# A change to a kernel

A Trainium2 kernel in raw Bass. Each change is traced through the code before it is run; then its result is given, and at the end why.

## The inputs

From the reference program:

~~~python
kernel_name = 'mk_macaron_d1_jaxref_r8_55cd96'
~~~

The reference program's inputs, by name, type and shape:

~~~text
L0_attn_x: float32 [8, 512, 128]
L0_attn_w_qkv: float32 [3072, 128]
L0_attn_w_fproj: float32 [64, 32]
L0_attn_b_fproj: float32 [64]
L0_attn_w_out: float32 [128, 1024]
L0_attn_b_out: float32 [128]
L0_ffn_gate_w: float32 [8, 128]
L0_ffn_we_gate: float32 [8, 128, 128]
L0_ffn_we_up: float32 [8, 128, 128]
L0_ffn_we_down: float32 [8, 128, 128]
L0_ffn_ws_gate: float32 [256, 128]
L0_ffn_ws_up: float32 [256, 128]
L0_ffn_ws_down: float32 [128, 256]
~~~

## The kernel

This version passes the check below. Parts that the changes do not touch are left out, as marked.

~~~python
from contextlib import ExitStack
import concourse.bass as bass
from concourse import mybir
F32 = mybir.dt.float32
F32R = mybir.dt.float32r
BF16 = mybir.dt.bfloat16
I32 = mybir.dt.int32
ALU = mybir.AluOpType
ACT = mybir.ActivationFunctionType
AX = mybir.AxisListType
P = 128
B, T, D = 8, 512, 128
TT = T // P
HEADS, DH = 16, 64
INNER = HEADS * DH
PAIRS = HEADS // 2
NF = 32
E, NSH, TOPK = 8, 2, 2
GROUPS = NSH + E
# ... lines 20 to 26 left out
NEWTON = 3
LN_STAGES = 7 + 3 * NEWTON
CB = 2
CT = CB * TT
CHUNKS = B // CB
WINDOW = CB * GROUPS
HALF_E = E // 2
PART = 5
# ... lines 35 to 47 stand in the diff
    first = [(b, g) for gs in (shared, routed) for b in range(CB) for g in gs]
    return first + [(b, g) for b in range(CB, B) for g in range(GROUPS)]
# ... lines 50 to 53 left out
class Steps:
    def __init__(self, eng, sem, base=0):
        self.eng, self.sem, self.base, self.n = eng, sem, base, 0
    def mark(self, ins):
        ins.then_inc(self.sem, 1)
        self.n += 1
    def wait(self):
        self.eng.wait_ge(self.sem, self.base + self.n)
    def link(self, ins):
        self.mark(ins)
        self.wait()
def macaron(nc, x, w_gate_up, w_down, gate_t, w_qk, w_v, w_out, b_out, fproj, bproj,
            rope, fourier, consts, consts_b, codes, rows, out):
    with ExitStack() as ctx:
# ... lines 68 to 76 left out
        gate_hl = sb("gate_hl", [P, 2 * CB, GATE_ROWS], F32R)
# ... lines 78 to 85 left out
        ident = sb("ident", [P, P])
# ... lines 87 to 100 left out
        work = sb("work", [P, 3 * 4096])
# ... lines 102 to 108 left out
        o_t = sb("o_t", [P, 2, T])
        rec_all = sb("rec_all", [P, 2, T])
        small = sb("small", [P, 5, CT])
        mask_b = sb("mask_b", [P, CT, E], BF16)
        count_b = sb("count_b", [P, E], BF16)
        count = sb("count", [P, E])
        tile_n = sb("tile_n", [P, E])
        comb_w = sb("comb_w", [P, B * TT, E])
        comb_rows = sb("comb_rows", [P, P])[0:CT * E, :]
        qk_h = sb("qk_h", [P, SETS, QK, T], F32R)
        qk_l = sb("qk_l", [P, SETS, QK, T], F32R)
# ... lines 120 to 126 stand in the diff
        chosen = route_room[:, 5 * CT * E:7 * CT * E].rearrange("p (w t e) -> p w t e", w=TOPK, e=E)
        neg_max = sb("neg_max", [P, 2, P])
# ... lines 129 to 132 left out
        o_raw = sb("o_raw", [P, 2, T])
        den_rows = sb("den_rows", [P, T])
        den_c = sb("den_c", [P, 2, 2, 2])
        rec_c = sb("rec_c", [P, 2, 2, 2, 2])
# ... lines 137 to 144 stand in the diff
        banks = ctx.enter_context(nc.psum_tensor("banks", [P, 8, T], F32))
        bank = [banks[:, i, :] for i in range(8)]
        in_x, in_ffn, in_att, in_small = sem("in_x"), sem("in_ffn"), sem("in_att"), sem("in_small")
        in_first, in_fourier, in_x0, in_down = sem("in_first"), sem("in_fourier"), sem("in_x0"), sem("in_down")
        consts_ready = sem("consts_ready")
        w_hi_ready, w_lo_ready = sem("w_hi_ready"), sem("w_lo_ready")
        fenc_ps, fenc_ready = sem("fenc_ps"), sem("fenc_ready")
        dve_step = {ph: sem(f"dve_step_{ph}") for ph in ("setup", "f1", "att", "f2")}
        stored = sem("stored")
        block = ctx.enter_context(nc.Block())
        def setup_sync(sp):
            for b in range(CB):
                sp.dma_start(x_tok[:, b], x[b].rearrange("(t p) d -> p t d", p=P)).then_inc(in_x0, 16)
            sp.dma_start(ident[:], consts).then_inc(in_first, 16)
            sp.dma_start(gate_w[:], gate_t).then_inc(in_first, 16)
# ... lines 160 to 239 left out
        def norm_stage(steps, n, xb):
            if n == 0:
                steps.wait()
# ... lines 243 to 246 left out
            else:
                steps.wait()
                for t in range(TT):
                    last = nc.vector.tensor_scalar(xn[:, t, :], xb(t), mean[:, t:t + 1], rs[:, t:t + 1],
# ... lines 251 to 254 left out
        def layer_norm(steps, xb):
            for n in range(LN_STAGES):
                last = norm_stage(steps, n, xb)
            return last
        def ffn(tag, last, share_d, follow=None):
            s = {n: sem(f"{tag}_{n}") for n in (
                "normed", "xn_ready", "xn_first", "xt_ps", "x_hi_ready", "x_lo_ready", "logits_t", "logits_copied", "logits", "shifted", "exps", "masks", "pos",
                "routed", "turned", "rows_ready", "gate_ps", "up_ps", "silu", "weighted", "gated", "down", "y_copied", "yt_ps", "x_done")}
            listed = tuple(sem(f"{tag}_listed{c}") for c in range(CHUNKS))
# ... lines 264 to 281 stand in the diff
                return max(i for i in range(N) if UNITS[i][0] == b)
            def first_of(b):
# ... lines 284 to 286 left out
            def hid(i):
                return hid_first[i % len(hid_first)] if i < WINDOW else hid_later[i % len(hid_later)]
# ... lines 289 to 295 stand in the diff
                return qk_h[:, 0, b % CB] if in_sets(b) else x2_hi[:, b % CB]
            def xl(b):
                return qk_l[:, 0, b % CB] if in_sets(b) else x2_lo[:, b % CB]
# ... lines 299 to 309 stand in the diff
                        pe.wait_ge(s["xn_ready"], max(b, 1))
                    if b >= CB:
                        pe.wait_ge(s["x_lo_ready"], b)
                    at_least(pe, s["x_done"], turns_before(b))
                    for t in range(TT):
                        ins = nc.tensor.transpose(front_ps(b)[:, t * P:(t + 1) * P], xn2[b % CB][:, t, :], ident[:])
                    ins.then_inc(s["xt_ps"], 1)
                def logits_t(c):
# ... lines 318 to 336 stand in the diff
                        nc.tensor.matmul(to[:, (t + 1) * E:].rearrange("p (t e) -> p t e", e=E), ones_b[:],
                                         mask_b[:, t:t + 1, :].broadcast_to([P, CT - 1 - t, E]),
                                         start=False, stop=False)
                    ins = nc.tensor.matmul(to, before_b[:], mask_b[:].rearrange("p t e -> p (t e)"),
                                           start=False, stop=True)
                    ins.then_inc(s["pos"], 1)
# ... lines 343 to 349 stand in the diff
                    if not last and g == PART and b == 0:
                        pe.wait_ge(w_lo_ready, 3)
# ... lines 352 to 356 left out
                def down(i):
                    b, g = UNITS[i]
                    if g < NSH:
                        pe.wait_ge(s["gated"], i + 1)
                    else:
# ... lines 362 to 367 stand in the diff
                    pe.wait_ge(s["y_copied"], b + 1)
                    pe.wait_ge(s["x_lo_ready"], fronts_before(b))
                    pe.wait_ge(s["logits_copied"], logits_before(b))
# ... lines 371 to 376 left out
                def period(i):
# ... lines 378 to 386 left out
                    if c < CHUNKS and q == LOGITS_AT + 1:
                        turn_logits(c)
                    if c < CHUNKS and q == POSITIONS_AT:
# ... lines 390 to 398 stand in the diff
                        fourier_terms(pe, XT)
                    for n in range(N):
                        if DOWN_AT[n] == i:
# ... lines 402 to 416 stand in the diff
                for i in range(N + LAG + 2):
                    period(i)
            def fronts_before(b):
                return CB + sum(1 for i in range(DOWN_AT[last_of(b)] + 1) if batch_at(i, FRONT_AT) is not None)
            def logits_before(b):
                return 1 + sum(1 for i in range(DOWN_AT[last_of(b)] + 1) if chunk(i)[0] < CHUNKS and chunk(i)[1] == LOGITS_AT)
# ... lines 423 to 431 stand in the diff
                        n = b % CB * TT + t
                        ins = nc.scalar.activation(xn2[b % CB][:, t, :], x_tok[:, b, t, :], ACT.Identity,
                                                   scale=rs_c[:, n:n + 1], bias=shift_c[:, n:n + 1])
                    ins.then_inc(s["xn_ready"], 1)
                def x_high(b):
                    act.wait_ge(s["xt_ps"], b + 1)
                    nc.scalar.activation(xh(b), front_ps(b)[:], ACT.Copy).then_inc(s["x_hi_ready"], 1)
# ... lines 439 to 445 stand in the diff
                def copy_shares(c):
# ... lines 447 to 453 stand in the diff
                    nc.scalar.activation(act_g[:, i % 2, :], G[i % 2][:], ACT.Silu).then_inc(s["silu"], 1)
                def copy_y(b):
                    act.wait_ge(s["down"], last_of(b) + 1)
                    at_least(act, s["yt_ps"], b)
                    nc.scalar.activation(y_f, Y[b % 2][:], ACT.Copy, scale=0.5).then_inc(s["y_copied"], 1)
                def period(i):
# ... lines 460 to 470 left out
                    if c < CHUNKS and q == EXPS_AT:
                        exponentials(c)
                    if not last and i == FOURIER_AT:
# ... lines 474 to 496 stand in the diff
                per_tile = lambda ap: ap.unsqueeze(1).broadcast_to([P, CT, E])
                def norm(n, c):
                    if n == 0:
                        at_least(dve, s["xn_ready"], CB * c - 1)
                        for j in range(CT):
                            steps.mark(nc.vector.bn_stats(stats_c[:, j, :], x_tok[:, CB * c + j // TT, j % TT, :]))
                    elif n < LN_STAGES - 1:
                        norm_small(steps, n, CT)
                    else:
                        steps.wait()
# ... lines 507 to 522 stand in the diff
                        tt(shifted, others, per_e(top), ALU.subtract).then_inc(s["shifted"], 1)
                    elif n == 4:
                        dve.wait_ge(s["exps"], c + 1)
# ... lines 526 to 542 left out
                    elif n == 18:
                        tt(mask_b[:], chosen[:, 0], chosen[:, 1], ALU.add).then_inc(s["masks"], 1)
# ... lines 545 to 561 left out
                def x_low(b):
                    dve.wait_ge(s["x_hi_ready"], b + 1)
                    tt(xl(b), front_ps(b)[:], xh(b), ALU.subtract).then_inc(s["x_lo_ready"], 1)
                def gated(i):
# ... lines 566 to 568 left out
                    tt(hid(i), act_g[:, i % 2, :], U[i % 2][:], ALU.mult).then_inc(s["gated"], 1)
                def first_tokens():
                    dve.wait_ge(s["normed"], 1)
                    for t in range(TT):
                        n = TT + t
                        ins = ts(xn2[1][:, t, :], x_tok[:, 1, t, :], rs_c[:, n:n + 1], shift_c[:, n:n + 1], ALU.mult, ALU.add)
                    ins.then_inc(s["xn_first"], 1)
                def residual(b):
                    dve.wait_ge(s["yt_ps"], b + 1)
                    xb = x_tok[:, b].rearrange("p t d -> p (t d)")
                    tt(xb, XT[:], xb, ALU.add).then_inc(s["x_done"], 1)
                def period(i):
                    if i < N:
                        gated(i)
                    c, q = chunk(i)
                    if not last and i == REST_AT:
# ... lines 585 to 591 stand in the diff
                    if c < CHUNKS:
                        for n in NORM_AT.get(q, ()):
                            norm(n, c)
                        for n in ROUTE_AT.get(q, ()):
# ... lines 596 to 620 stand in the diff
                def weighted(i):
                    b, g = UNITS[i]
                    if (g - NSH) % HALF_E == 0:
                        pool.wait_ge(in_share[b % 2][(g - NSH) // HALF_E], 16 * (b // 2 + 1))
                    pool.wait_ge(s["gated"], i + 1)
# ... lines 626 to 632 stand in the diff
            def sync(sp):
                def share_out(c):
                    sp.wait_ge(s["rows_ready"], c + 1)
                    sp.dma_start(share_d[c].rearrange("b t e n -> (b t e) n"), comb_rows).then_inc(listed[c], 16)
                def share_in(b):
# ... lines 638 to 641 left out
                    elif not last and b == 1:
                        sp.wait_ge(w_lo_ready, 3)
                    for h in range(2):
                        of = share_d[c, b % CB, :, HALF_E * h:HALF_E * (h + 1), :].unsqueeze(0)
                        sp.dma_start(share[b % 2][:, h], of.broadcast_to([P, TT, HALF_E, P]))\
                          .then_inc(in_share[b % 2][h], 16)
# ... lines 648 to 658 stand in the diff
                        sp.wait_ge(s["down"], WINDOW)
                        attention_weights(sp)
                if last:
                    for b in range(B - 3, B):
                        store(b)
                    sp.wait_ge(stored, 16 * B)
            return dict(tensor=pe, scalar=act, vector=dve, gpsimd=pool, sync=sync, x_done=s["x_done"], s=s, units=N)
        def attention():
# ... lines 667 to 676 left out
            KQ, MT, XT = SA, SB[:, 0, 0:P], SB[:, 1, :]
            OWN = (slice(0, DH), slice(DH, P))
            Q, K = 0, 1
            N = B * PAIRS
            HALF = T // 2
            W_ALL = 3 + PAIRS + 2
# ... lines 683 to 689 stand in the diff
                    eng.wait_ge(sem_, n)
# ... lines 691 to 697 left out
            def qk_high(act, b):
                act.wait_ge(in_att, 16 * 6)
                pair = bass.ds(b, 1)
                nc.scalar.activation(qk_hi[:, pair], st_qk[:, pair], ACT.Copy).then_inc(w_hi_ready, 1)
            def qk_low(dve, b):
                dve.wait_ge(w_hi_ready, b + 4)
                pair = bass.ds(b, 1)
                nc.vector.tensor_tensor(qk_lo[:, pair], st_qk[:, pair], qk_hi[:, pair],
                                        ALU.subtract).then_inc(w_lo_ready, 1)
# ... lines 707 to 719 left out
            def early_norm(dve, n):
                norm_count.eng = dve
                last = norm_stage(norm_count, n, lambda t: x_tok[:, 0, t, :])
# ... lines 723 to 733 left out
            def early_dve(dve, k):
                if FILL_FROM <= k < FILL_FROM + 2 * PAIRS and k % 2 == 0:
                    qk_low(dve, (k - FILL_FROM) // 2)
                if k in (1, 2):
                    cols = slice((k - 1) * T, k * T)
                    dve.wait_ge(w_hi_ready, 3 + PAIRS + k)
                    nc.vector.tensor_tensor(v_lo[:, cols], st_v[:, cols], v_hi[:, cols],
                                            ALU.subtract).then_inc(w_lo_ready, 1)
                if k == 0:
                    dve.wait_ge(ffn1["x_done"], 1)
# ... lines 744 to 747 left out
                for at, part, done in ((EARLY_K, K, "early_roped"), (EARLY_Q, Q, "roped")):
                    if k == at:
                        dve.wait_ge(s["k_ps" if part == K else "qk_ps"], 1)
                        nc.vector.tensor_tensor(turn[:, 0, part], W, rope_t[:, 0, :], ALU.mult)
                        nc.vector.tensor_tensor(side[:, part], W, rope_t[:, 1, :], ALU.mult).then_inc(s[done], 1)
            def front(b, to):
                for t in range(TT):
                    ins = nc.tensor.transpose(to[:, t * P:(t + 1) * P], xn[:, t, :], ident[:])
                ins.then_inc(s["xt_ps"], 1)
# ... lines 757 to 761 left out
            def x_low(dve, b, of):
# ... lines 763 to 769 stand in the diff
                    if p == PERIODS[0]:
                        pe.wait_ge(w_lo_ready, W_ALL)
# ... lines 772 to 820 left out
                def apply_v(g, kt):
# ... lines 822 to 834 left out
                def denominators(g, p):
                    pe.wait_ge(s["v_ready"], min(p + 4, B * 2 * TT))
                    at_least(pe, s["den_copied"], g)
                    pe.wait_ge(s["first_sum"], g + 1)
                    for n, kt in enumerate((2, 3, 0)):
                        for h in range(2):
                            for a in range(2):
                                c, first = 32 * (2 * h + a), h * T + a * HALF
                                ins = nc.tensor.matmul(W[c:c + 32, 0:HALF], ones_f[:],
                                                       pt[:, g % 2, kt, first:first + HALF], start=(n == 0), stop=(n == 2))
                    ins.then_inc(s["den_ps"], 1)
                def project_out(g, p):
                    pe.wait_ge(s["o_ready"], g + 1)
                    pe.wait_ge(s["o_copied"], min(p, N))
                    at_least(pe, s["y_done"], g)
                    for t in range(TT):
                        ins = nc.tensor.matmul(O[:, t * P:(t + 1) * P], o_t[:, g % 2, t * P:(t + 1) * P],
                                               wo[:, g % PAIRS, :], start=True, stop=True)
                    ins.then_inc(s["y_ps"], 1)
                def period(p):
                    new, ahead, nxt, last = p + 3, p + 2, p + 1, p - 1
                    if exists(nxt):
                        maxima(nxt, 2)
                    if exists(p):
                        scores(p, 0)
# ... lines 860 to 870 stand in the diff
                        front(front_at(p), XT)
# ... lines 872 to 882 left out
                    if exists(ahead):
# ... lines 884 to 893 stand in the diff
                def values(p):
# ... lines 895 to 897 left out
                    nc.scalar.activation(v_all[:, t, half * T:(half + 1) * T], W, ACT.Copy).then_inc(s["v_ready"], 1)
                def exponentials(g, kt):
                    act.wait_ge(s["scores"], g * TT + kt + 1)
                    if kt == 0:
                        at_least(act, s["den_ps"], g - 1)
                    nc.scalar.activation(pt[:, g % 2, kt, :], S[kt].rearrange("p h q -> p (h q)"),
                                         ACT.Exp, scale=QSCALE).then_inc(s["probs"], 1)
                def high(g, part, summed, done):
                    act.wait_ge(summed, g + 1)
                    nc.scalar.activation(qk_h[:, g % SETS, part], turn[:, g % 2, part], ACT.Copy).then_inc(done, 1)
                def normalise_tokens(b):
                    act.wait_ge(s["norms"], 1)
                    act.wait_ge(s["xt_ps"], b)
# ... lines 911 to 915 left out
                def copy_o(g):
                    act.wait_ge(s["o_ps"], g + 1)
                    at_least(act, s["o_ready"], g - 1)
                    nc.scalar.activation(o_raw[:, g % 2], O, ACT.Copy).then_inc(s["o_copied"], 1)
                def copy_den(g):
                    act.wait_ge(s["den_ps"], g + 1)
                    at_least(act, s["den_out"], 16 * g)
                    nc.scalar.activation(den_rows[:, 0:HALF], W[:, 0:HALF], ACT.Copy).then_inc(s["den_copied"], 1)
                def period(p):
                    ahead, last = p + 2, p - 1
# ... lines 926 to 928 left out
                    if exists(ahead):
                        high(ahead, K, s["k_sum"], s["k_high"])
# ... lines 931 to 936 stand in the diff
                        values(p)
                    if exists(p):
                        exponentials(p, 2)
                        exponentials(p, 3)
                    if front_at(p + 1) is not None:
# ... lines 942 to 950 stand in the diff
                    dve.wait_ge(s["turned"], 64 * g)
                    for to, part in ((turn[:, g % 2], 0), (side[:], 1)):
# ... lines 953 to 967 left out
                def reciprocals(g):
                    dve.wait_ge(s["den_in"], 16 * (g + 1))
                    at_least(dve, s["rec_out"], 16 * (g - 1))
                    nc.vector.reciprocal(rec_c[:, g % 2], den_c[:]).then_inc(s["rec_ready"], 1)
                def residual(g):
                    dve.wait_ge(s["y_ps"], g + 1)
                    dve.wait_ge(s["bias_added"], g // PAIRS + 1)
                    xb = x_tok[:, g // PAIRS].rearrange("p t d -> p (t d)")
                    nc.vector.tensor_tensor(xb, O, xb, ALU.add).then_inc(s["y_done"], 1)
                    dve.wait_ge(s["y_done"], g + 1)
                steps = Steps(dve, dve_step["att"])
# ... lines 979 to 983 left out
                def small_steps(p, i):
# ... lines 985 to 987 left out
                    elif n == LN_STAGES - 2:
                        steps.wait()
                        nc.vector.scalar_tensor_tensor(shift_all[:], mean_all[:], -1.0, rs_all[:], ALU.mult,
                                                       ALU.mult).then_inc(s["norms"], 1)
                def norm(p, i):
                    if p in SMALL_AT:
                        small_steps(p, i)
                def period(p):
                    new, ahead, nxt, last = p + 3, p + 2, p + 1, p - 1
# ... lines 997 to 1004 left out
                    if exists(p - 2):
                        reciprocals(p - 2)
# ... lines 1007 to 1012 stand in the diff
                        rope(new)
                    norm(p, 3)
                    if exists(ahead):
                        maxima(ahead, 0)
# ... lines 1017 to 1026 stand in the diff
                    nc.gpsimd.tensor_tensor(turn[:, g % 2, part], turn[:, g % 2, part], fenc[:],
                                            ALU.add).then_inc(s["with_fourier"], 1)
                def turned_part(g, part, done, n):
                    pool.wait_ge(s["turned"], 64 * (g + 1))
                    pool.wait_ge(s["with_fourier"], 2 * g + n)
                    nc.gpsimd.tensor_tensor(turn[:, g % 2, part], turn[:, g % 2, part], side_turned[:, part],
                                            ALU.add).then_inc(done, 1)
                def low(g, part, high):
                    pool.wait_ge(high, g + 1)
                    return nc.gpsimd.tensor_tensor(qk_l[:, g % SETS, part], turn[:, g % 2, part], qk_h[:, g % SETS, part],
                                                   ALU.subtract)
                def first_sum(g):
                    pool.wait_ge(s["first_applied"], g + 1)
                    nc.gpsimd.tensor_tensor(pt[:, g % 2, 0, :], pt[:, g % 2, 0, :], pt[:, g % 2, 1, :],
                                            ALU.add).then_inc(s["first_sum"], 1)
                def normalise(g):
                    pool.wait_ge(rec_in[g % 2], 32 * (g // 2 + 1))
                    pool.wait_ge(s["o_copied"], g + 1)
                    at_least(pool, s["y_ps"], g - 1)
                    nc.gpsimd.tensor_tensor(o_t[:, g % 2], o_raw[:, g % 2], rec_all[:, g % 2],
                                            ALU.mult).then_inc(s["o_ready"], 1)
                def bias(b):
                    if b:
                        pool.wait_ge(s["xn_ready"], b)
                    nc.gpsimd.tensor_tensor(x_tok[:, b], x_tok[:, b], bo[:].unsqueeze(1).broadcast_to([P, TT, D]),
                                            ALU.add).then_inc(s["bias_added"], 1)
                def period(p):
                    new, ahead = p + 3, p + 2
# ... lines 1055 to 1061 left out
                    if exists(ahead):
                        low(ahead, K, s["k_high"])
                        low(ahead, Q, s["q_high"]).then_inc(s["low"], 1)
# ... lines 1065 to 1068 left out
                        fourier_part(new, Q, s["roped"], 2)
                pool.wait_ge(fenc_ready, 1)
# ... lines 1071 to 1077 stand in the diff
                    at_least(sp, s["q_sum"], g)
                    for h in range(2):
                        for a in range(2):
                            first = h * DH + a * half
                            sp.dma_start(side_turned[first:first + half],
                                         side[h * DH + 1 - a:(h + 1) * DH:2]).then_inc(s["turned"], 16)
                def reciprocals_out(g):
                    sp.wait_ge(s["rec_ready"], g + 1)
                    sp.dma_start(rec_d[g].rearrange("h (a p c) -> p h a c", a=2, p=P), rec_c[:, g % 2]).then_inc(s["rec_out"], 16)
                def reciprocals_in(g):
                    sp.wait_ge(s["rec_out"], 16 * (g + 1))
                    at_least(sp, s["o_ready"], g - 1)
                    for h in range(2):
                        sp.dma_start(rec_all[h * DH:(h + 1) * DH, g % 2],
                                     rec_d[g, h:h + 1].broadcast_to([DH, T])).then_inc(rec_in[g % 2], 16)
                def den_in(g):
                    sp.wait_ge(s["den_copied"], g + 1)
                    at_least(sp, s["rec_ready"], g)
                    sp.dma_start(den_d[g], den_rows[0:P:32, 0:HALF]).then_inc(s["den_out"], 16)
# ... lines 1097 to 1102 stand in the diff
                        reciprocals_in(p - 2)
                    if exists(p + 3):
# ... lines 1105 to 1111 stand in the diff
        ffn2 = ffn("f2", True, share_d[1])
        @block.sync
# ... lines 1114 to 1140 left out
def kernel(L0_attn_x, L0_attn_w_qkv, L0_attn_w_fproj, L0_attn_b_fproj, L0_attn_w_out, L0_attn_b_out,
# ... lines 1142 to 1150 left out
    turned = np.r_[2 * np.arange(half) + 1, 2 * np.arange(half)]
# ... lines 1152 to 1168 left out
    ident = np.eye(P, dtype=np.float32)
    before = np.triu(np.ones((P, P), np.float32), 1)
# ... lines 1171 to 1201 left out
~~~

## The check

Each version is built for the chip and then run in the instruction-level simulator with its race detector on. The run must end, and the outputs must be finite and agree with the reference within bounds. A version can fail by a data race, a semaphore race, a deadlock, NaN or inf, wrong values, a read of memory that it has not written, or a refusal by the build. The simulator fills memory that was never written with NaN and refuses most reads of bytes that still belong to an earlier tile.

## Change 1, to the kernel above

~~~diff
--- before.py
+++ after.py
@@ -35,13 +35,13 @@
 GATE_ROWS = 2 * CB * E
 LAG = 3
 REST_AT = 1
-FIRST_SHIFT = 2
 TOKENS_AT, FRONT_AT = (4, 5), (6, 7)
 LOGITS_AT, EXPS_AT, POSITIONS_AT, SHARES_AT = 8, 10, 13, 15
 NORM_AT = {1: range(0, 4), 2: range(4, 10), 3: range(10, 16)}
 ROUTE_AT = {9: range(0, 4), 10: range(4, 8), 11: range(8, 13), 12: range(13, 19), 13: range(19, 22), 14: range(22, 24)}
 FIRST_ROUTE_AT = {0: range(4, 12), 1: range(12, 19), 2: range(19, 22), 3: range(22, 24)}
-FIRST_POSITIONS_AT, FIRST_SHARES_AT = 3, 4
+JOIN_NORM_AT = {54: range(0, 4), 55: range(4, 8), 56: range(8, 12), 57: range(12, 16)}
+JOIN_TOKENS_AT, JOIN_FRONTS_AT, JOIN_LOGITS_AT = 61, 62, 63
 FOURIER_AT = 17
 def ffn_units():
     shared, routed = range(NSH), range(NSH, GROUPS)
@@ -120,7 +120,6 @@
         turn = sb("turn", [P, 2, QK, T])
         side = sb("side", [P, QK, T])
         side_turned = sb("side_turned", [P, QK, T])
-        act_g = o_t[:, 0:2, :]
         route_room = side_turned[:].rearrange("p q t -> p (q t)")
         routing = lambda n: route_room[:, n * CT * E:(n + 1) * CT * E].rearrange("p (t e) -> p t e", e=E)
         shifted, exps, probs, others, equal = (routing(n) for n in range(5))
@@ -137,8 +136,10 @@
         den_d = nc.dram_tensor("den_d", (B * PAIRS, 4, T // 2), F32).ap()
         rec_d = nc.dram_tensor("rec_d", (B * PAIRS, 2, T), F32).ap()
         fourier_s, fproj_s = turn[0:NF, 0, 0, :], turn[0:NF, 0, 1, 0:P]
-        hid_later = [turn[:, 1, 0], turn[:, 1, 1], o_raw[:, 0], o_raw[:, 1]]
-        hid_first = [work[:, n * T:(n + 1) * T] for n in range(6)] + hid_later
+        alone_later = [turn[:, 1, 0], turn[:, 1, 1], o_raw[:, 0], o_raw[:, 1]]
+        alone_first = [work[:, n * T:(n + 1) * T] for n in range(6)] + alone_later
+        joined_later = [o_raw[:, 0], o_raw[:, 1], turn[:, 1, 0], turn[:, 1, 1]]
+        joined_first = [work[:, n * T:(n + 1) * T] for n in range(8)] + joined_later[2:]
         xn2 = [xn, sb("xn_odd", [P, TT, D])]
         share_d = [nc.dram_tensor(f"share_{n}", (CHUNKS, CB, TT, E, P), F32).ap() for n in range(2)]
         bproj_s = sb("bproj_s", [P, 1])
@@ -264,18 +265,31 @@
             in_share = tuple(tuple(sem(f"{tag}_in_share{n}{h}") for h in range(2)) for n in range(2))
             G, U, Y = (bank[0], bank[1]), (bank[2], bank[3]), (bank[4], bank[5])
             XT, LP = bank[6], bank[7]
-            logits_ps = LP[:, 0:2 * CT * E].rearrange("p (t b a e) -> p b t a e", b=CB, a=2, e=E)
-            pos_ps = LP[:, 0:CT * E]
-            rows_ps = LP[0:CT * E, 2 * CT * E:2 * CT * E + P]
-            y_f, log_t = rec_all[:, 0, :], rec_all[:, 1, :]
+            y_f, log_t = rec_all[:, 0, :], side[:, 0] if last else rec_all[:, 1, :]
+            act_g = turn[:, 0] if last else o_t
+            hid_first, hid_later = (joined_first, joined_later) if last else (alone_first, alone_later)
+            first_shift = 4 if last else 2
+            first_positions, first_shares = (0, 1) if last else (3, 4)
+            first_route = {0: range(22, 24)} if last else FIRST_ROUTE_AT
             step_sem, route_sem = dve_step[tag], sem(f"{tag}_route_step")
+            steps, routed = Steps(None, step_sem), Steps(None, route_sem)
             N = len(UNITS)
+            def logits_bank(c):
+                return bank[4] if last and c == 0 else XT
+            def small_bank(c):
+                return bank[5] if last and c == 0 else LP
+            def logits_ps(c):
+                return small_bank(c)[:, 0:2 * CT * E].rearrange("p (t b a e) -> p b t a e", b=CB, a=2, e=E)
+            def pos_ps(c):
+                return small_bank(c)[:, 0:CT * E]
+            def rows_ps(c):
+                return small_bank(c)[0:CT * E, 2 * CT * E:2 * CT * E + P]
             def at_least(eng, sem_, n):
                 if n > 0:
                     eng.wait_ge(sem_, n)
             def chunk(i):
                 c = i // WINDOW + 1
-                return c, i % WINDOW - (FIRST_SHIFT if c == 1 else 0)
+                return c, i % WINDOW - (first_shift if c == 1 else 0)
             def experts(i):
                 return sum(1 for b, g in UNITS[0:i] if g >= NSH)
             def last_of(b):
@@ -289,7 +303,7 @@
             def used_by(i):
                 return max((n for n in range(i) if hid(n) is hid(i)), default=-1)
             def front_ps(b):
-                return bank[5] if b == 1 else XT
+                return bank[5] if b == 1 else bank[4] if last and b == 0 else XT
             def in_sets(b):
                 return (b // CB % 2 == 0) != last
             def xh(b):
@@ -299,11 +313,10 @@
             def batch_at(i, at):
                 c, q = chunk(i)
                 return CB * c + at.index(q) if c < CHUNKS and q in at else None
-            def after_attention(eng):
-                if last:
-                    eng.wait_ge(att["y_done"], att["ys"])
-            def pe(pe):
+            def pe(pe, ahead=None):
                 def front(b):
+                    if last and b == CB:
+                        pe.wait_ge(att["y_done"], att["ys"])
                     if b == 1:
                         pe.wait_ge(s["xn_first"], 1)
                     else:
@@ -318,19 +331,19 @@
                     pe.wait_ge(s["x_lo_ready"], CB * (c + 1))
                     for n in range(2 * CB):
                         x_part = xl if n % 2 else xh
-                        ins = nc.tensor.matmul(XT[0:GATE_ROWS, :], gate_hl[:, n], x_part(CB * c + n // 2),
+                        ins = nc.tensor.matmul(logits_bank(c)[0:GATE_ROWS, :], gate_hl[:, n], x_part(CB * c + n // 2),
                                                start=(n == 0), stop=(n == 2 * CB - 1))
                     ins.then_inc(s["logits_t"], 1)
                 def turn_logits(c):
                     pe.wait_ge(s["logits_copied"], c + 1)
                     at_least(pe, s["rows_ready"], c)
                     for t in range(TT):
-                        ins = nc.tensor.transpose(LP[:, t * GATE_ROWS:(t + 1) * GATE_ROWS], log_t[0:GATE_ROWS, t * P:(t + 1) * P],
+                        ins = nc.tensor.transpose(small_bank(c)[:, t * GATE_ROWS:(t + 1) * GATE_ROWS], log_t[0:GATE_ROWS, t * P:(t + 1) * P],
                                                   ident[0:GATE_ROWS, 0:GATE_ROWS])
                     ins.then_inc(s["logits"], 1)
                 def positions(c):
                     pe.wait_ge(s["masks"], c + 1)
-                    to = pos_ps
+                    to = pos_ps(c)
                     nc.tensor.matmul(to.rearrange("p (t e) -> p t e", e=E), ones_b[:],
                                      count_b[:].unsqueeze(1).broadcast_to([P, CT, E]), start=True, stop=False)
                     for t in range(CT - 1):
@@ -343,7 +356,7 @@
                 def turn_shares(c):
                     pe.wait_ge(s["routed"], c + 1)
                     own_tiles = comb_w[:, CT * c:CT * (c + 1), :].rearrange("p t e -> p (t e)")
-                    nc.tensor.transpose(rows_ps, own_tiles, ident[:]).then_inc(s["turned"], 1)
+                    nc.tensor.transpose(rows_ps(c), own_tiles, ident[:]).then_inc(s["turned"], 1)
                 def gate_up(i):
                     b, g = UNITS[i]
                     pe.wait_ge(s["x_lo_ready"], b + 1)
@@ -362,6 +375,8 @@
                         pe.wait_ge(s["weighted"], experts(i + 1))
                     if i == first_of(b):
                         at_least(pe, s["y_copied"], b - 1)
+                        if b == 1:
+                            pe.wait_ge(s["rows_ready"], 1)
                     nc.tensor.matmul(Y[b % 2], down_w[:, g, :], hid(i), start=(i == first_of(b)),
                                      stop=(i == last_of(b))).then_inc(s["down"], 1)
                 def transpose_y(b):
@@ -390,9 +405,9 @@
                         positions(c)
                     if c < CHUNKS and q == SHARES_AT:
                         turn_shares(c)
-                    if i == FIRST_POSITIONS_AT:
+                    if i == first_positions:
                         positions(0)
-                    if i == FIRST_SHARES_AT:
+                    if i == first_shares:
                         turn_shares(0)
                     if not last and i == FOURIER_AT:
                         pe.wait_ge(s["x_done"], 1)
@@ -402,15 +417,25 @@
                             down(n)
                     if follow:
                         follow["tensor"](pe, i - N + GROUPS)
-                after_attention(pe)
-                pe.wait_ge(in_first, 32)
-                for b in range(CB):
-                    front(b)
-                pe.wait_ge(w_lo_ready, 1)
-                pe.wait_ge(consts_ready, 5)
-                logits_t(0)
-                turn_logits(0)
+                    if last:
+                        att["tensor"](pe, i)
+                if ahead == "fronts":
+                    for b in range(CB):
+                        front(b)
+                elif ahead == "logits":
+                    logits_t(0)
+                elif ahead == "turn":
+                    turn_logits(0)
+                if ahead:
+                    return
                 if not last:
+                    pe.wait_ge(in_first, 32)
+                    for b in range(CB):
+                        front(b)
+                    pe.wait_ge(w_lo_ready, 1)
+                    pe.wait_ge(consts_ready, 5)
+                    logits_t(0)
+                    turn_logits(0)
                     pe.wait_ge(w_lo_ready, 2)
                     pe.wait_ge(in_down, 16)
                     pe.wait_ge(in_small, 16 * 2)
@@ -423,9 +448,11 @@
             def turns_before(b):
                 at = next((i for i in range(N) if batch_at(i, FRONT_AT) == b), -1)
                 return sum(1 for i in range(at + 1) if turned_at(i) is not None)
-            def act(act):
+            def act(act, ahead=None):
                 def tokens(b):
                     c = b // CB
+                    if last and b == 0:
+                        act.wait_ge(att["xt_ps"], B)
                     act.wait_ge(s["normed"], c + 1)
                     at_least(act, s["xt_ps"], b - 1)
                     for t in range(TT):
@@ -439,7 +466,7 @@
                 def copy_logits(c):
                     act.wait_ge(s["logits_t"], c + 1)
                     at_least(act, s["logits"], c)
-                    nc.scalar.activation(log_t[0:GATE_ROWS], XT[0:GATE_ROWS], ACT.Copy).then_inc(s["logits_copied"], 1)
+                    nc.scalar.activation(log_t[0:GATE_ROWS], logits_bank(c)[0:GATE_ROWS], ACT.Copy).then_inc(s["logits_copied"], 1)
                 def exponentials(c):
                     act.wait_ge(s["shifted"], c + 1)
                     nc.scalar.activation(exps, shifted, ACT.Exp).then_inc(s["exps"], 1)
@@ -447,7 +474,7 @@
                     act.wait_ge(s["turned"], c + 1)
                     if c:
                         act.wait_ge(listed[c - 1], 16)
-                    nc.scalar.activation(comb_rows, rows_ps, ACT.Copy).then_inc(s["rows_ready"], 1)
+                    nc.scalar.activation(comb_rows, rows_ps(c), ACT.Copy).then_inc(s["rows_ready"], 1)
                 def silu(i):
                     act.wait_ge(s["gate_ps"], i + 1)
                     at_least(act, s["gated"], i - 1)
@@ -474,23 +501,35 @@
                         fourier_encoding(act, XT)
                     if c < CHUNKS and q == SHARES_AT:
                         copy_shares(c)
-                    if i == FIRST_SHARES_AT:
+                    if i == first_shares:
                         copy_shares(0)
                     if turned_at(i + 1) is not None:
                         copy_y(turned_at(i + 1))
                     if follow:
                         follow["scalar"](act, i - N + GROUPS)
-                after_attention(act)
-                tokens(0)
+                    if last:
+                        att["scalar"](act, i)
+                if ahead == "tokens":
+                    tokens(0)
+                elif ahead == "high":
+                    for b in range(CB):
+                        x_high(b)
+                elif ahead == "logits":
+                    copy_logits(0)
+                elif ahead == "exps":
+                    exponentials(0)
+                if ahead:
+                    return
                 if not last:
+                    tokens(0)
                     gate_up_high(act, 0)
-                for b in range(CB):
-                    x_high(b)
-                copy_logits(0)
-                exponentials(0)
+                    for b in range(CB):
+                        x_high(b)
+                    copy_logits(0)
+                    exponentials(0)
                 for i in range(N + LAG + 2):
                     period(i)
-            def dve(dve):
+            def dve(dve, ahead=None):
                 tt, ts, stt = nc.vector.tensor_tensor, nc.vector.tensor_scalar, nc.vector.scalar_tensor_tensor
                 reduce = nc.vector.tensor_reduce
                 per_e = lambda ap: ap.unsqueeze(2).broadcast_to([P, CT, E])
@@ -507,16 +546,16 @@
                         stt(shift_c[:], mean_c[:], -1.0, rs_c[:], ALU.mult, ALU.mult).then_inc(s["normed"], 1)
                 def route(n, c):
                     of_tiles = lambda ap: ap.rearrange("p (b t) e -> p b t e", b=CB)
-                    before_it = pos_ps.rearrange("p (t e) -> p t e", e=E)
+                    before_it = pos_ps(c).rearrange("p (t e) -> p t e", e=E)
                     top, first, rest = (small[:, m] for m in range(3))
                     best = small[:, 3:3 + TOPK]
                     now = slice(CT * c, CT * (c + 1))
                     routed.wait()
                     if n == 0:
                         dve.wait_ge(s["logits"], c + 1)
-                        routed.mark(nc.vector.tensor_copy(of_tiles(equal), logits_ps[:, :, :, 1, :]))
+                        routed.mark(nc.vector.tensor_copy(of_tiles(equal), logits_ps(c)[:, :, :, 1, :]))
                     elif n == 1:
-                        routed.mark(tt(of_tiles(others), logits_ps[:, :, :, 0, :], of_tiles(equal), ALU.add))
+                        routed.mark(tt(of_tiles(others), logits_ps(c)[:, :, :, 0, :], of_tiles(equal), ALU.add))
                     elif n == 2:
                         routed.mark(reduce(top, others, AX.X, ALU.max))
                     elif n == 3:
@@ -585,7 +624,7 @@
                         gate_up_low(dve, 1)
                     if turned_at(i) is not None:
                         residual(turned_at(i))
-                    for n in FIRST_ROUTE_AT.get(i, ()):
+                    for n in first_route.get(i, ()):
                         route(n, 0)
                     if batch_at(i, FRONT_AT) is not None:
                         x_low(batch_at(i, FRONT_AT))
@@ -596,25 +635,39 @@
                             route(n, c)
                     if follow:
                         follow["vector"](dve, i - N + GROUPS)
-                steps, routed = Steps(dve, step_sem), Steps(dve, route_sem)
-                after_attention(dve)
-                routed.mark(nc.vector.memset(count[:], 0.0))
-                routed.mark(nc.vector.memset(count_b[:], 0.0))
+                    if last:
+                        att["vector"](dve, i)
+                def norm_first(stages):
+                    for n in stages:
+                        if n == 0:
+                            routed.mark(nc.vector.memset(count[:], 0.0))
+                            routed.mark(nc.vector.memset(count_b[:], 0.0))
+                        norm(n, 0)
+                steps.eng = routed.eng = dve
+                if ahead in JOIN_NORM_AT:
+                    norm_first(JOIN_NORM_AT[ahead])
+                elif ahead == "tokens":
+                    first_tokens()
+                elif ahead == "low":
+                    for b in range(CB):
+                        x_low(b)
+                elif ahead == "route":
+                    for n in range(22):
+                        route(n, 0)
+                if ahead:
+                    return
                 if not last:
                     dve.wait_ge(in_x0, 16 * CB)
-                for n in range(LN_STAGES):
-                    norm(n, 0)
-                if not last:
+                    norm_first(range(LN_STAGES))
                     gate_low(dve)
-                first_tokens()
-                for b in range(CB):
-                    x_low(b)
-                if not last:
+                    first_tokens()
+                    for b in range(CB):
+                        x_low(b)
                     gate_up_low(dve, 0)
                     dve.wait_ge(in_x, 16 * (B - CB))
                     dve.wait_ge(in_small, 16 * 2)
-                for n in range(4):
-                    route(n, 0)
+                    for n in range(4):
+                        route(n, 0)
                 for i in range(N + LAG + 2):
                     period(i)
             def pool(pool):
@@ -626,7 +679,6 @@
                     tiled = hid(i).rearrange("p (t n) -> p t n", t=TT)
                     nc.gpsimd.tensor_tensor(tiled, tiled, share[b % 2][:, (g - NSH) // HALF_E, :, (g - NSH) % HALF_E, :],
                                             ALU.mult).then_inc(s["weighted"], 1)
-                after_attention(pool)
                 for i in range(N):
                     if UNITS[i][1] >= NSH:
                         weighted(i)
@@ -648,11 +700,14 @@
                 def store(b):
                     sp.wait_ge(s["x_done"], b + 1)
                     sp.dma_start(out[b].rearrange("(t p) d -> p t d", p=P), x_tok[:, b]).then_inc(stored, 16)
-                after_attention(sp)
                 for c in range(CHUNKS):
                     share_out(c)
+                    if last and c == 0:
+                        sp.wait_ge(att["den_ps"], att["ys"])
                     for b in range(CB * c, CB * (c + 1)):
                         share_in(b)
+                        if last and b == 0:
+                            att["sync"](sp, True)
                         if last and b >= 3:
                             store(b - 3)
                     if not last and c == 1:
@@ -683,7 +738,7 @@
             FILL_FROM = -2 * PAIRS
             EARLY_NORM_AT = {0: range(0, 4), 1: range(4, 7), 2: range(7, 10), 3: range(10, 13), 4: range(13, 16)}
             EARLY_FRONT, EARLY_K, EARLY_Q = 5, 7, 8
-            PERIODS = range(-3, N + 3)
+            PERIODS = range(-3, N)
             STATS_AT, SMALL_AT = (-2, -1), (0, 1, 2, 3)
             def at_least(eng, sem_, n):
                 if n > 0:
@@ -763,7 +818,7 @@
                 dve.wait_ge(s["x_hi_ready"], b + 1)
                 nc.vector.tensor_tensor(x2_lo[:, b % 2], of, x2_hi[:, b % 2],
                                         ALU.subtract).then_inc(s["x_lo_ready"], 1)
-            def pe(pe):
+            def pe(pe, tail=None):
                 def values(p):
                     b, half, t = value_tile(p)
                     cols, tok = slice(half * T, (half + 1) * T), slice(t * P, (t + 1) * P)
@@ -860,11 +915,17 @@
                         scores(p, 1)
                     if exists(nxt):
                         maxima(nxt, 3)
+                    if p == JOIN_LOGITS_AT:
+                        ffn2["tensor"](pe, "logits")
                     if exists(last):
                         for kt in range(TT):
                             apply_v(last, kt)
+                    if p == JOIN_LOGITS_AT:
+                        ffn2["tensor"](pe, "turn")
                     if exists(nxt):
                         turn_maxima(nxt, p)
+                    if p == JOIN_FRONTS_AT:
+                        ffn2["tensor"](pe, "fronts")
                     if front_at(p) is not None:
                         pe.wait_ge(s["xn_ready"], front_at(p))
                         at_least(pe, s["probs"], p * TT + 2)
@@ -884,10 +945,20 @@
                         maxima(ahead, 1)
                     if exists(last):
                         denominators(last, p)
-                pe.wait_ge(ffn1["x_done"], B)
-                for p in PERIODS:
-                    period(p)
-            def act(act):
+                if tail is None:
+                    pe.wait_ge(ffn1["x_done"], B)
+                    for p in PERIODS:
+                        period(p)
+                    for kt in range(TT):
+                        apply_v(N - 1, kt)
+                elif tail == 0:
+                    project_out(N - 3, N)
+                    denominators(N - 1, N)
+                elif tail == 5:
+                    project_out(N - 2, N)
+                elif tail == 9:
+                    project_out(N - 1, N)
+            def act(act, tail=None):
                 def x_high(b):
                     act.wait_ge(s["xt_ps"], b + 1)
                     nc.scalar.activation(x2_hi[:, b % 2], XT, ACT.Copy).then_inc(s["x_hi_ready"], 1)
@@ -931,6 +1002,12 @@
                         high(ahead, Q, s["q_sum"], s["q_high"])
                     if exists(last):
                         copy_o(last)
+                    if p == JOIN_TOKENS_AT:
+                        ffn2["scalar"](act, "tokens")
+                    if p == JOIN_FRONTS_AT:
+                        ffn2["scalar"](act, "high")
+                    if p == JOIN_LOGITS_AT:
+                        ffn2["scalar"](act, "logits")
                     if front_at(p) is not None:
                         x_high(front_at(p))
                     if value_tile(p):
@@ -942,9 +1019,15 @@
                         normalise_tokens(front_at(p + 1))
                     if exists(last):
                         copy_den(last)
-                for p in PERIODS:
-                    period(p)
-            def dve(dve):
+                    if p == JOIN_LOGITS_AT:
+                        ffn2["scalar"](act, "exps")
+                if tail is None:
+                    for p in PERIODS:
+                        period(p)
+                    copy_o(N - 1)
+                elif tail == 0:
+                    copy_den(N - 1)
+            def dve(dve, tail=None):
                 def rope(g):
                     dve.wait_ge(s["qk_ps"], g + 1)
                     at_least(dve, s["low"], g - 1)
@@ -1007,6 +1090,12 @@
                     norm(p, 2)
                     if exists(nxt):
                         spread_maxima(nxt)
+                    if p in JOIN_NORM_AT:
+                        ffn2["vector"](dve, p)
+                    if p == JOIN_TOKENS_AT:
+                        ffn2["vector"](dve, "tokens")
+                    if p == JOIN_FRONTS_AT:
+                        ffn2["vector"](dve, "low")
                     if front_at(p) is not None:
                         x_low(dve, front_at(p), XT)
                     if exists(new) and new > 0:
@@ -1017,10 +1106,22 @@
                         maxima(ahead, 1)
                     if exists(p - 3):
                         residual(p - 3)
+                    if p == JOIN_LOGITS_AT:
+                        ffn2["vector"](dve, "route")
                 assert LN_STAGES == len(SMALL_AT) * 4
-                dve.wait_ge(ffn1["x_done"], B)
-                for p in PERIODS:
-                    period(p)
+                if tail is None:
+                    dve.wait_ge(ffn1["x_done"], B)
+                    for p in PERIODS:
+                        period(p)
+                elif tail == 1:
+                    reciprocals(N - 2)
+                    residual(N - 3)
+                elif tail == 5:
+                    reciprocals(N - 1)
+                elif tail == 6:
+                    residual(N - 2)
+                elif tail == 10:
+                    residual(N - 1)
             def pool(pool):
                 def fourier_part(g, part, roped, n):
                     pool.wait_ge(roped, g + 1)
@@ -1071,7 +1172,11 @@
                 pool.wait_ge(ffn1["x_done"], B)
                 for p in PERIODS:
                     period(p)
-            def sync(sp):
+                normalise(N - 3)
+                first_sum(N - 1)
+                normalise(N - 2)
+                normalise(N - 1)
+            def sync(sp, tail=False):
                 half = DH // 2
                 def turn_partitions(g):
                     sp.wait_ge(s["roped"], g + 1)
@@ -1097,6 +1202,10 @@
                     sp.wait_ge(s["den_out"], 16 * (g + 1))
                     sp.dma_start(den_c[:].rearrange("p h a c -> p (h a) c"),
                                  den_d[g].rearrange("r (p c) -> p r c", p=P)).then_inc(s["den_in"], 16)
+                if tail:
+                    reciprocals_out(N - 1)
+                    reciprocals_in(N - 1)
+                    return
                 for p in PERIODS:
                     if exists(p - 2):
                         reciprocals_out(p - 2)
@@ -1105,7 +1214,11 @@
                         turn_partitions(p + 3)
                     if exists(p - 1):
                         den_in(p - 1)
+                reciprocals_out(N - 2)
+                reciprocals_in(N - 2)
+                den_in(N - 1)
             return dict(tensor=pe, scalar=act, vector=dve, gpsimd=pool, sync=sync, y_done=s["y_done"], ys=N,
+                        xt_ps=s["xt_ps"], den_ps=s["den_ps"],
                         early=dict(tensor=early_pe, scalar=early_act, vector=early_dve))
         att = attention()
         ffn1 = ffn("f1", False, share_d[0], follow=att["early"])
~~~

### Trace

1. The diff in order, without judgement.
 - Constants: `FIRST_SHIFT`, `FIRST_POSITIONS_AT` and `FIRST_SHARES_AT` go; `JOIN_NORM_AT` (54 to 57) and `JOIN_TOKENS_AT, JOIN_FRONTS_AT, JOIN_LOGITS_AT = 61, 62, 63` come.
 - Buffers: `act_g` becomes `turn[:, 0]` in the second FFN, `log_t` becomes `side[:, 0]`, and the hidden slots become eight of `work` plus `turn[:, 1]`, then `o_raw` and `turn[:, 1]`.
 - Banks: for `last`, chunk 0 uses bank 4 for logits and bank 5 for the small results; `front_ps(0)` is bank 4.
 - `chunk(i)`: the shift is 4 when `last`, else 2.
 - `after_attention` goes from five queues. `front(CB)` on PE gains a wait on `att["y_done"]`.
 - `down` of batch 1 waits `rows_ready` 1.
 - PE, ACT and DVE of the FFN gain `ahead` pieces, called from attention periods 54 to 63.
 - Attention loops end at period N-1; part of the remainder becomes `tail` pieces, called as `att[...](eng, i)` at the end of FFN periods, while PE's `apply_v(N - 1)` and ACT's `copy_o(N - 1)` stand right after the loop.
 - Pool and sync run their last attention pieces in line, and sync has a tail in `share_in`.

2. Sizes of the loops. `GROUPS` = 2 + 8 = 10, `WINDOW` = 2 * 10 = 20, attention `N` = 8 * 8 = 64. FFN `UNITS` has 4 + 16 + 60 = 80 entries. `PERIODS = range(-3, N)` ends at 63.

3. `log_t` in `side[:, 0]`. Does the copy at attention period 63 overwrite bytes that the turning DMA still reads? The DMA for pair 63 raises `turned`, Pool's `turned_part` waits `64 * (g + 1)` and raises `q_sum`, and ACT's `high(63, Q, ...)` waits on that sum at period 61. ACT's `copy_logits(0)` comes later on the same queue, so the read has landed. The routing tables in `side_turned` are written by DVE after `logits`, which follows that same copy, and Pool's read of `side_turned` raised `q_sum`. Both close.

4. `act_g` in `turn[:, 0]`. The last reader of set 0 is Pool's `low(62, ...)`, which raises `low`. Scores for pair 62 consume `qk_l`, and ACT takes its exponentials from `scores` long before `silu(0)`. The PE-side wait on `low` is in left-out lines, so this stays as shown.

5. Banks 4 and 5. Which attention tensors sit there is in lines 667 to 676, left out. `MT` and `XT` lie in `SB`, and `front` at period 62 comes after `turn_maxima(nxt, p)`. The printed lines do not settle the bank numbers, so no finding is taken from them.

6. Routing join at period 63. DVE ends that period with `for n in range(22): route(n, 0)`, which at n = 4 waits `exps` 1. ACT issues `exponentials(0)` after `copy_den(62)`, which needs `den_ps` 63, from PE's `denominators(62)`, which needs `first_sum` 63 from Pool. Pool's `normalise` waits on reciprocals that DVE produced earlier (`reciprocals(61)` precedes the route in period 63). `exponentials(0)` also waits `shifted`, raised by route step 3 on DVE before step 4. No cycle shows in these lines.

7. Tail pieces and `y_done`. `residual(p - 3)` at attention period 63 is pair 60, so `y_done` stands at 61. The rest:
 - `tail == 1`: `residual(N - 3)`, pair 61, giving 62;
 - `tail == 6`: pair 62, giving 63;
 - `tail == 10`: pair 63, giving 64.
 The producers on PE are `project_out` at tails 0, 5 and 9, each ahead of its residual. Pool runs `normalise(N - 1)` before its FFN loop, and sync runs its tail after `share_in(0)`. `share_out(0)` needs `rows_ready` 1: DVE routes 22 and 23 in period 0, PE turns the shares and ACT copies them in period 1. That chain runs ahead of tail 10. `reciprocals(N - 1)` at tail 5 needs `den_in` 64, from `copy_den(N - 1)` at ACT tail 0; that closes too.

8. The new wait in `front`: `if last and b == CB: pe.wait_ge(att["y_done"], att["ys"])`, with `ys=N` = 64. So front(2) of the second FFN cannot start until `residual(63)` is done. Where does DVE issue that residual relative to its own need of front(2)? In DVE's `period(i)` the order is `gated(i)`, `residual(turned_at(i))`, the first routes, then `if batch_at(i, FRONT_AT) is not None: x_low(batch_at(i, FRONT_AT))`, then norms and routes, and at the end `if last: att["vector"](dve, i)`.

9. The index. `chunk(i)` returns `c = i // WINDOW + 1` and `i % WINDOW - first_shift` for c = 1. For i = 9: c = 1, q = 5, not in `FRONT_AT = (6, 7)`. For i = 10: c = 1, q = 10 - 4 = 6, so `batch_at` gives 2 * 1 + 0 = 2. For i = 11: batch 3. Thus `x_low(2)` stands in DVE period 10, before the tail of the same period, and `residual(N - 1)` is `tail == 10`.

10. The chain followed:
 - `x_low(2)`: `dve.wait_ge(s["x_hi_ready"], b + 1)`, value 3.
 - `x_hi_ready` 3 comes from `x_high(2)`, which does `act.wait_ge(s["xt_ps"], b + 1)`, value 3. Each `x_high` and each front increments by one, and the join at period 62 supplies only batches 0 and 1.
 - `xt_ps` 3 comes from front(2), which waits `y_done` 64.
 - `y_done` 64 comes only from the 64th `residual`, on DVE behind `x_low(2)`.
 The Trainium skill's PSUM page states that the VectorE queue is strict FIFO, so the residual cannot pass the blocked subtraction.

11. Can another path break the cycle? The semaphores in this chain belong to the FFN's own `s`; attention's `xt_ps` is in another dictionary, as `att["xt_ps"]` shows. The exact PE line that calls front is left out, but whatever its period, front(2) carries the wait. Nor is `tail == 10` reached twice or earlier: attention's `vector` is called with `i` only at the period's end. The cycle does not depend on timing.

12. Remaining places, briefly. `down` of batch 1 waits `rows_ready` 1 before writing bank 5, which protects `rows_ps(0)`. Batch 0's first `down` writes bank 4, whose logits readers precede `exps`. The `work` slots overlap attention data in left-out lines; nothing certain follows there.

13. Ranking. The possible bank or slot hazards of steps 4, 5 and 12 rest on unprinted lines. The cycle of steps 8 to 11 is certain on every schedule: DVE at period 10 waits for a front that waits for a residual queued behind it. The forecast is a hang in the second FFN at period 10.

Verdict before the run: it deadlocks (chance of passing: 4 in 100).

### Result

The version deadlocked.

~~~text
DeadlockException: Deadlock detected!
simulate(): machine quiescent with 8 timeline(s) still parked — deadlock:
  Core 0: ACT waits for PE, PE waits for DVE, DVE waits for ACT.
  Core 0: ACT is stuck at I-3149 (Activation, kernel.py:465): f2_xt_ps (Sem197) is 2 and must be >= 3. PE I-14638 (Matmult, kernel.py:328) would add 1, but comes 4 instructions after I-14634, where PE is stuck; 5 more instructions would add to it.
  Core 0: PE is stuck at I-14634 (EventSemaphore, just before kernel.py:328): att_y_done (Sem150) is 63 and must be >= 64. DVE I-6081 (TensorTensor, kernel.py:1059) would add 1, but comes 2 instructions after I-6078, where DVE is stuck.
  Core 0: DVE is stuck at I-6078 (TensorTensor, kernel.py:603): f2_x_hi_ready (Sem198) is 2 and must be >= 3. ACT I-3149 (Activation, kernel.py:465) would add 1, but ACT is stuck at it; 5 more instructions would add to it.
  Core 0: SP is stuck at I-1209 (DMACopy, kernel.py:688): f2_rows_ready (Sem209) is 1 and must be >= 2. ACT I-3188 (Activation, kernel.py:477) would add 1, but comes 27 instructions after I-3149, where ACT is stuck; 2 more instructions would add to it.
  Core 0: PL is stuck at I-17042 (TensorTensor, kernel.py:680): f2_gated (Sem214) is 11 and must be >= 12. DVE I-6086 (TensorTensor, kernel.py:608) would add 1, but comes 5 instructions after I-6078, where DVE is stuck; 68 more instructions would add to it.
~~~

## Trying a fix

Steps 8 to 11 found it: DVE stands at I-6078, line 603, wanting `f2_x_hi_ready` 3; ACT at I-3149 wants `f2_xt_ps` 3; PE at I-14634 wants `att_y_done` 64. DVE's `residual(N - 1)` must come before `x_low(2)`, so it moves to tail 9.

~~~diff
--- before.py
+++ after.py
@@ -1121,5 +1121,5 @@
                 elif tail == 6:
                     residual(N - 2)
-                elif tail == 10:
+                elif tail == 9:
                     residual(N - 1)
             def pool(pool):
~~~

DVE raises `y_done` to 64 at the end of period 9, before `x_low(2)` in period 10, while `front(2)` keeps its wait. The residual needs `project_out(N - 1)`, which PE issues at its own tail 9; PE's work up to there needs no later DVE product in the printed lines. The remaining risk is a race or a second wait later in the second FFN, in reused banks or `work` slots of unprinted lines. Chance of passing: 85 in 100.

The patched version passed the check.

The run confirms that with `residual(N - 1)` at `tail == 9` the program ends with sound outputs; it was not run on a chip. The patch cures the fault: `front(2)` keeps its wait for all 64 residuals. It gives up the freedom of DVE to issue `gated(10)` before that residual. Calling `att["vector"](dve, i)` ahead of `x_low` in `period` would be another place, untested.

## Why change 1 failed

A wait on an in-order queue can be met only by increments that do not stand behind it on that queue. The strict FIFO order of VectorE is stated in the Trainium skill's PSUM page. Before the change, attention's loop ran to period N + 2, so DVE had issued every residual before its first instruction of the second FFN. A chip would hang likewise: the same increments never arrive (not run).

The trace in hindsight. The decision fell in steps 8 to 10, which hold.

Step 7 is false where it says "needs `den_in` 64": the code waits `16 * (g + 1)`, which for pair 63 is 1024. Its conclusion is unaffected. Step 11 is false where it says that the semaphores in the chain belong to the FFN's own `s`: `y_done` is attention's, waited on as `att["y_done"]`; the cycle stands all the same. Step 1 is inexact where it puts sync's tail in `share_in`: the call stands in sync's loop after `share_in(0)`.

Steps 4, 5 and 12 rested partly on left-out lines. The result settles step 11's doubt about the unprinted front call, since PE is stuck on that very wait. The bank and slot doubts are settled only as far as the simulator's pass of the patched version reaches.

To carry over. When a change moves a producer's last increments into later periods of another phase's loop, work out the period in which each engine first needs the total, and check that on the producer's queue the increment is issued before any instruction which waits, directly or through other engines, for that total.
